# A change to a kernel

A Trainium2 kernel in Tile. Each change is traced through the code before it is run; then its result is given, and at the end why.

## The kernel

This version passes the check below. Parts that the changes do not touch are left out, as marked.

~~~python
from contextlib import ExitStack
import concourse.bass as bass
import concourse.tile as tile
from concourse import mybir
from concourse.masks import make_identity
from concourse._compat import with_exitstack
F32 = mybir.dt.float32
BF16 = mybir.dt.bfloat16
AF = mybir.ActivationFunctionType
ALU = mybir.AluOpType
PSUM = bass.MemoryType.PSUM
DRAM = bass.MemoryType.DRAM
P = 128
L = 512
NEG = -3.0e38
OFF = -1.0e30
EXP_LN = "natural_log_exp_and_others"
class InOrder:
    def __init__(self, tc, engine):
        self.tc, self.engine = tc, engine
    def __getattr__(self, name):
        f = getattr(self.engine, name)
        return lambda *args, **kw: self.tc.keep_in_program_order(f(*args, **kw))
def bc(ap, shape):
    return ap.to_broadcast(list(shape))
@with_exitstack
def conv_attn_hybrid(ctx: ExitStack, tc: tile.TileContext, x, w_in, conv_w, conv_b, w_xproj, w_dt, b_dt,
                     a_log, d_param, w_out, w_kv, q_proj, gate_w, gate_b, weight1, weight2, out):
    nc = tc.nc
    NB, C, HH, WW = x.shape
    T = HH * WW
    NBLK = T // L
    NCH = T // P
    DI = w_in.shape[1] // 2
    NH2 = DI // P
    R, N = w_dt.shape[0], a_log.shape[1]
    NX = R + 2 * N
    KC = conv_w.shape[1]
    HD = q_proj.shape[0]
    E = gate_w.shape[0]
    HID = weight1.shape[2]
    NHB = HID // P
    O = weight2.shape[2]
    GC = C // 32
    assert C == P and O == P and NH2 == 2 and T % L == 0 and 2 * E == P and NB % 2 == 0
    x_f = x.rearrange("b c h w -> b c (h w)")
    out_f = out.rearrange("b c h w -> b c (h w)")
    dram = ctx.enter_context(tc.tile_pool(name="dram", bufs=1, space=DRAM))
    t2_d = dram.tile([NB, C, T], F32, name="t2_d")
    g_d = dram.tile([NB // 2, P, T], F32, name="g_d")
    const = ctx.enter_context(tc.tile_pool(name="const", bufs=1))
    ident = const.tile([P, P], F32, name="ident")
    make_identity(nc, ident)
    ones = const.tile([P, P], F32, name="ones")
    nc.gpsimd.memset(ones, 1.0)
    mean_w = const.tile([P, P], F32, name="mean_w")
    nc.gpsimd.memset(mean_w, 1.0 / C)
    eps = const.tile([P, 1], F32, name="eps")
    nc.gpsimd.memset(eps, 1e-5)
    def chunk_mean(ps, src, blk):
        m = ps.tile([P, L], F32, tag="ps", name="mean_ps")
        nc.tensor.matmul(m, mean_w, src[:, bass.ts(blk, L)], start=True, stop=True)
        return m
    def token_rstd(act, ps, acc, pool, src):
        var = acc.tile([P, L], F32, tag="acc", name="var_ps")
        for blk in range(NBLK):
            m = chunk_mean(ps, src, blk)
            cen = pool.tile([P, L], F32, tag="cen", name="cen_s")
# ... lines 69 to 73 left out
        rstd = pool.tile([P, NCH], F32, tag="rstd", name="rstd")
# ... lines 75 to 77 left out
    def layer_norm(ps, pool, dst, src, rstd, blk):
        m = chunk_mean(ps, src, blk)
        nc.vector.tensor_tensor(dst, src[:, bass.ts(blk, L)], m, ALU.subtract)
        diag = pool.tile([P, L // P, P], F32, tag="diag", name="diag")
        for c in range(L // P):
            k = blk * (L // P) + c
            nc.gpsimd.tensor_scalar(diag[:, c, :], ident, rstd[:, k : k + 1], None, ALU.mult)
        r = ps.tile([P, L], F32, tag="ps", name="rstd_ps")
        nc.tensor.matmul(r, ones, diag.rearrange("p c t -> p (c t)"), start=True, stop=True)
        nc.vector.tensor_tensor(dst, dst, r, ALU.mult)
    with ExitStack() as st:
        wp = st.enter_context(tc.tile_pool(name="wp", bufs=1))
        ps = st.enter_context(tc.tile_pool(name="ps", bufs=3, space=PSUM))
        acc = st.enter_context(tc.tile_pool(name="acc", bufs=1, space=PSUM))
        yps = st.enter_context(tc.tile_pool(name="yps", bufs=1, space=PSUM))
        bps = st.enter_context(tc.tile_pool(name="bps", bufs=1, space=PSUM))
        PE, DVE, ACT, POOL, SP = (InOrder(tc, e) for e in (nc.tensor, nc.vector, nc.scalar, nc.gpsimd, nc.sync))
        cmat = wp.tile([P, P], F32, name="cmat")
        nc.vector.tensor_tensor(cmat, ident, mean_w, ALU.subtract)
        identb = wp.tile([P, P], BF16, name="identb")
        nc.vector.tensor_copy(identb, ident)
        maskb = wp.tile([P, P], BF16, name="maskb")
        gmat = wp.tile([P, P], F32, name="gmat")
# ... lines 101 to 106 left out
        wc = wp.tile([P, KC, DI], F32, name="wc")
        wz = wp.tile([P, DI], F32, name="wz")
        wx = wp.tile([P, NH2, NX], F32, name="wx")
        wdt = wp.tile([R, DI], F32, name="wdt")
        wo = wp.tile([P, NH2, C], F32, name="wo")
        a_neg = wp.tile([P, NH2, N], F32, name="a_neg")
        cb = wp.tile([P, NH2], F32, name="cb")
        bdt = wp.tile([P, NH2], F32, name="bdt")
        dpar = wp.tile([P, NH2], F32, name="dpar")
        wk = wp.tile([P, HD, P], F32, name="wk")
        wv = wp.tile([P, HD, P], F32, name="wv")
        q1 = wp.tile([P, 4, 2, 32], F32, name="q1")
        e1 = wp.tile([P, L // P * 4, 2, 32], F32, name="e1")
        lh = [wp.tile([P, L], F32, name=f"lh{u}") for u in range(2)]
        rh = wp.tile([P, 4, L], F32, name="rh")
        carry = wp.tile([P, L // P, P], F32, name="carry")
        negc = wp.tile([P, 1], F32, name="negc")
# ... lines 124 to 148 left out
        with tc.tile_pool(name="prep", bufs=1) as prep:
            mask = prep.tile([P, P], F32, name="mask")
# ... lines 151 to 154 left out
            wxs = prep.tile([P, DI], F32, name="wxs")
            nc.sync.dma_start(wxs, w_in[:, :DI])
            cw = prep.tile([P, DI, KC], F32, name="cw")
# ... lines 158 to 160 left out
            qn = prep.tile([HD, P], F32, name="qn")
            nc.sync.dma_start(qn, q_proj)
            qt_ps = ps.tile([P, L], F32, tag="ps", name="qt_ps")
# ... lines 164 to 166 left out
            kvn = prep.tile([P, HD, 2, C], F32, name="kvn")
            nc.sync.dma_start(kvn, w_kv.rearrange("(h d two) c -> d h two c", h=HD, two=2))
            for j, dst in ((0, wk), (1, wv)):
                for g in range(HD // 4):
                    tp = ps.tile([P, 4, P], F32, tag="ps", name="kvt_ps")
                    for h in range(4):
                        nc.tensor.transpose(tp[:, h, :], kvn[:, 4 * g + h, j, :], ident)
                    nc.vector.tensor_copy(dst[:, bass.ts(g, 4), :], tp)
        xp = st.enter_context(tc.tile_pool(name="xp", bufs=2))
        xbp = st.enter_context(tc.tile_pool(name="xbp", bufs=2))
        mp = st.enter_context(tc.tile_pool(name="mp", bufs=2))
        m1 = st.enter_context(tc.tile_pool(name="m1", bufs=1))
        dap = st.enter_context(tc.tile_pool(name="dap", bufs=9))
        hp_ = st.enter_context(tc.tile_pool(name="hp", bufs=2))
        bcp = st.enter_context(tc.tile_pool(name="bcp", bufs=4))
        tmp = st.enter_context(tc.tile_pool(name="tmp", bufs=5))
        vp_ = st.enter_context(tc.tile_pool(name="vp", bufs=L // P))
        a1 = st.enter_context(tc.tile_pool(name="a1", bufs=1))
        stp = st.enter_context(tc.tile_pool(name="stp", bufs=2))
        bcd = st.enter_context(tc.tile_pool(name="bcd", bufs=3, space=DRAM))
        NK = NB * NBLK
        blocks, gn, res, att = {}, {}, {}, {}
        def load_exp():
            tc.keep_in_program_order(nc.scalar.preload_act_table_set(EXP_LN))
        def softplus(out_, in_, bias):
            ACT.activation(out_, in_, AF.Softplus, bias=bias)
        def bank(name):
            return ps.tile([P, L], F32, tag="ps", name=name)
        def short(name):
            return tmp.tile([P, L], F32, tag="tmp", name=name)
        def gn_load(b, i):
            if i == 0:
                gn[b] = dict(stats=stp.tile([P, NBLK, 6], F32, tag="stats", name="stats"))
            t = short("xs")
            SP.dma_start(t, x_f[b, :, bass.ts(i, L)])
            gn[b]["t"] = t
        def gn_stats(b, i):
            DVE.bn_stats(gn[b]["stats"][:, i, :], gn[b]["t"])
        def gn_end(b):
            mv = stp.tile([P, 2], F32, tag="mv", name="mv")
            DVE.bn_aggr(mv, gn[b]["stats"].rearrange("p a b -> p (a b)"))
            gp = bank("gn_ps")
            PE.matmul(gp[:, 0:1], gmat, mv[:, 0:1], start=True, stop=True)
            gs = stp.tile([P, 4], F32, tag="gs", name="gs")
            DVE.tensor_copy(gs[:, 0:1], gp[:, 0:1])
            DVE.tensor_tensor(gs[:, 1:2], mv[:, 0:1], gs[:, 0:1], ALU.subtract)
            DVE.tensor_tensor(gs[:, 1:2], gs[:, 1:2], gs[:, 1:2], ALU.mult)
            DVE.tensor_tensor(gs[:, 1:2], gs[:, 1:2], mv[:, 1:2], ALU.add)
            gp2 = bank("gn_ps2")
            PE.matmul(gp2[:, 0:1], gmat, gs[:, 1:2], start=True, stop=True)
            ACT.activation(gs[:, 2:3], gp2[:, 0:1], AF.Ln, bias=eps)
            ACT.activation(gs[:, 3:4], gs[:, 2:3], AF.Exp, scale=-0.5)
            DVE.tensor_scalar(gs[:, 1:2], gs[:, 0:1], gs[:, 3:4], -1.0, ALU.mult, ALU.mult)
            gn[b]["gs"] = gs
        def load_block(k):
            b, i = divmod(k, NBLK)
            t = xbp.tile([P, KC - 1 + L], F32, tag="xb", name="xb")
            if i == 0:
                POOL.memset(t[:, : KC - 1], 0.0)
                SP.dma_start(t[:, KC - 1 :], x_f[b, :, :L])
            else:
                SP.dma_start(t, x_f[b, :, i * L - (KC - 1) : (i + 1) * L])
            blocks[k] = dict(k=k, b=b, i=i, xb=t)
        def norm_block(k):
            w = blocks[k]
            t, gs = w["xb"], gn[w["b"]]["gs"]
            t = t[:, KC - 1 :] if w["i"] == 0 else t
            ACT.activation(t, t, AF.Identity, bias=gs[:, 1:2], scale=gs[:, 3:4])
        def conv(k, a):
            w = blocks[k]
            pt = w[f"xs{a}"] = bank("xs_ps")
            for t in range(KC):
                PE.matmul(pt, wc[:, t, bass.ts(a, P)], w["xb"][:, t : t + L], start=(t == 0), stop=(t == KC - 1))
        def conv_silu(k):
            w = blocks[k]
            xc = w["xc"] = mp.tile([P, NH2, L], F32, tag="xc", name="xc")
            for a in range(NH2):
                ACT.activation(xc[:, a, :], w[f"xs{a}"], AF.Silu, bias=cb[:, a : a + 1])
        def gate_silu(k):
            w = blocks[k]
            z = w["z"] = m1.tile([P, NH2, L], F32, tag="z", name="z")
            for a in range(NH2):
                pt = bank("z_ps")
                PE.matmul(pt, wz[:, bass.ts(a, P)], w["xb"][:, KC - 1 :], start=True, stop=True)
                ACT.activation(z[:, a, :], pt, AF.Silu)
        def xproj(k):
            w = blocks[k]
            pt = bank("dbl_ps")
            for a in range(NH2):
                PE.matmul(pt[:NX, :], wx[:, a, :], w["xc"][:, a, :], start=(a == 0), stop=(a == NH2 - 1))
            dbl = w["dbl"] = m1.tile([NX, L], F32, tag="dbl", name="dbl")
            ACT.copy(dbl, pt[:NX, :])
            bcs = w["bcs"] = bcd.tile([2 * N, L], F32, tag="bcs", name="bcs")
            SP.dma_start(bcs, dbl[R:, :])
        def delta(k):
            w = blocks[k]
            d = w["delta"] = mp.tile([P, NH2, L], F32, tag="delta", name="delta")
            for a in range(NH2):
                pt = bank("dt_ps")
                PE.matmul(pt, wdt[:, bass.ts(a, P)], w["dbl"][:R, :], start=True, stop=True)
                softplus(d[:, a, :], pt, bdt[:, a : a + 1])
        def delta_x(k):
            w = blocks[k]
            du = w["du"] = m1.tile([P, NH2, L], F32, tag="du", name="du")
            DVE.tensor_tensor(du, w["delta"], w["xc"], ALU.mult)
        def skip(k):
            xc = blocks[k]["xc"]
            for a in range(NH2):
                ACT.activation(xc[:, a, :], xc[:, a, :], AF.Copy, scale=dpar[:, a : a + 1])
        def load_bc(k, n):
            w = blocks[k]
            t = w["bc", n] = bcp.tile([P, 2, L], F32, tag="bc", name="bct")
            SP.dma_start(t, w["bcs"][n : n + N + 1 : N, :].partition_broadcast(P))
        def decay(k, n):
            w = blocks[k]
            da = w["da", n] = dap.tile([P, NH2, L], F32, tag="da", name="da")
            for a in range(NH2):
                ACT.activation(da[:, a, :], w["delta"][:, a, :], AF.Exp, scale=a_neg[:, a, n : n + 1])
        def product(k, n):
            w = blocks[k]
            bx = w["bx"] = bps.tile([P, NH2, L], F32, tag="bx", name="bx")
            DVE.tensor_tensor(bx, w["du"], bc(w["bc", n][:, 0:1, :], [P, NH2, L]), ALU.mult)
        def scan(k, n):
            w = blocks[k]
            b, i = w["b"], w["i"]
            if n == 0 and i == 0:
                gn[b]["state"] = stp.tile([P, N, NH2], F32, tag="state", name="state")
            bt, da, bx = w.pop(("bc", n)), w["da", n], w.pop("bx")
            h = w["h", n] = hp_.tile([P, NH2, L], F32, tag="h", name="h")
            for a in range(NH2):
                DVE.tensor_tensor_scan(h[:, a, :], da[:, a, :], bx[:, a, :],
                                       0.0 if i == 0 else gn[b]["state"][:, n, a : a + 1], ALU.mult, ALU.add)
            POOL.tensor_tensor(da, h, bc(bt[:, 1:2, :], [P, NH2, L]), ALU.mult)
        def keep_state(k, n):
            w = blocks[k]
            h = w.pop(("h", n))
            if w["i"] < NBLK - 1:
                ACT.copy(gn[w["b"]]["state"][:, n, :], h[:, :, L - 1])
        def add_y(k, n):
            w = blocks[k]
            if n < 0:
                w["y"] = yps.tile([P, L // P, DI], F32, tag="y", name="y_ps")
                src = w["xc"]
            else:
                src = w.pop(("da", n))
            for c in range(L // P):
                for a in range(NH2):
                    PE.matmul(w["y"][:, c, bass.ts(a, P)], src[:, a, bass.ts(c, P)], ident,
                              start=(n < 0 and c % 2 == 0 and a == 0), stop=(n == N - 1),
                              is_transpose=True, skip_group_check=True)
        def take_y(k):
            w = blocks[k]
            yt = w["yt"] = m1.tile([P, L // P, DI], F32, tag="yt", name="yt")
            for c in range(0, L // P, 2):
                ACT.copy(yt[:, c : c + 2, :], w["y"][:, c : c + 2, :])
        def turn_y(k):
            w = blocks[k]
            for a in range(NH2):
                yb = w[f"yb{a}"] = bank("yb_ps")
                for c in range(L // P):
                    PE.transpose(yb[:, bass.ts(c, P)], w["yt"][:, c, bass.ts(a, P)], ident)
        def gate(k):
            w = blocks[k]
            for a in range(NH2):
                DVE.tensor_tensor(w["z"][:, a, :], w[f"yb{a}"], w["z"][:, a, :], ALU.mult)
        def out_proj(k):
            w = blocks[k]
            w["o"] = bank("o_ps")
            for a in range(NH2):
                PE.matmul(w["o"], wo[:, a, :], w["z"][:, a, :], start=(a == 0), stop=(a == NH2 - 1))
        def load_residual(b):
            res[b] = xp.tile([P, T], F32, tag="xt", name="xt")
            SP.dma_start(res[b], x_f[b])
        def set_aside(k):
            w = blocks[k]
            o = short("o")
            ACT.copy(o, w["o"])
            w["o"] = o
        def residual(k):
            w = blocks.pop(k)
            J = L // HH
            xv = res[w["b"]].rearrange("p (i j) -> p j i", j=WW)[:, w["i"] * J : (w["i"] + 1) * J, :]
            DVE.tensor_tensor(xv, xv, w["o"].rearrange("p (j i) -> p j i", j=J), ALU.add)
        def where(m):
            b, i = divmod(m, NBLK)
            return b, i, res[b][:, bass.ts(i, L)]
        def ln_center(m):
            b, i, xs = where(m)
            s = att[m] = dict(cen=bank("cen_ps"))
            PE.matmul(s["cen"], cmat, xs, start=True, stop=True)
        def ln_square(m):
            s = att[m]
            s["sq"] = short("sq")
            ACT.activation(s["sq"], s["cen"], AF.Square)
        def ln_scale(m):
            s = att[m]
            var = bank("var_ps")
            PE.matmul(var, mean_w, s.pop("sq"), start=True, stop=True)
            s["rstd"] = short("rstd")
            ACT.activation(s["rstd"], var, AF.Ln, bias=eps)
            ACT.activation(s["rstd"], s["rstd"], AF.Exp, scale=-0.5)
        def ln_apply(m):
            s = att[m]
            s["xn"] = a1.tile([P, L], F32, tag="xn", name="xn")
            DVE.tensor_tensor(s["xn"], s.pop("cen"), s.pop("rstd"), ALU.mult)
        def key(m, h):
            s = att[m]
            kp = bank("k_ps")
            PE.matmul(kp, wk[:, h, :], s["xn"], start=True, stop=True)
            s["kt", h] = short("kt")
            ACT.activation(s["kt", h], kp, AF.Silu)
        def score(m, g):
            s = att[m]
            if g == 0:
                s["s"] = acc.tile([P, L], F32, tag="acc", name="s_ps")
            for j in range(4):
                PE.matmul(s["s"][32 * j : 32 * j + 32, :], q1[:, j, g, :], s.pop(("kt", 4 * g + j)),
                          start=(g == 0), stop=(g == 1))
        def score_max(m):
            b, i = divmod(m, NBLK)
            s = att[m]
            if i == 0:
                gn[b]["mx"] = stp.tile([P, 1], F32, tag="mx0", name="mx0")
                gn[b]["den"] = stp.tile([P, 1], F32, tag="den0", name="den0")
            s["e"] = a1.tile([P, L], F32, tag="e", name="e", bufs=2)
            mx = s["mx"] = a1.tile([P, L], F32, tag="mx", name="mx")
            DVE.tensor_tensor_scan(mx, bc(negc, [P, L]), s["s"], NEG if i == 0 else gn[b]["mx"], ALU.max, ALU.max)
            DVE.tensor_copy(gn[b]["mx"], mx[:, L - 1 : L])
            DVE.tensor_tensor(s["e"], s["s"], mx, ALU.subtract)
        def spread_weights(m):
            s = att[m]
            for u in range(2):
                for q in range(2):
                    r = 64 * u + 32 * q
                    SP.dma_start(lh[u][64 * u + 2 * q : 64 * u + 2 * q + 2, :], s["e"][r : r + 2, :])
        def score_exp(m):
            s = att[m]
            ACT.activation(s["e"], s["e"], AF.Exp)
        def score_sum(m):
            b, i = divmod(m, NBLK)
            s = att[m]
            DVE.tensor_tensor_scan(s["mx"], bc(ones[:, 0:1], [P, L]), s["e"], 0.0 if i == 0 else gn[b]["den"],
                                   ALU.mult, ALU.add)
            DVE.tensor_copy(gn[b]["den"], s["mx"][:, L - 1 : L])
        def turn_weights(m):
            s = att[m]
            et = bank("et_ps")
            for c in range(L // P):
                PE.transpose(et[:, bass.ts(c, P)], s["e"][:, bass.ts(c, P)], ident)
            etv = et.rearrange("p (n q) -> p n q", q=32)[:, :, 0:2]
            ACT.copy(e1.rearrange("p n g q -> p n (g q)")[:, :, 0::33], etv)
        def score_log(m):
            s = att[m]
            ACT.activation(s["mx"], s["mx"], AF.Ln)
            for u in range(2):
                for q in range(2):
                    r = 64 * u + 32 * q
                    SP.dma_start(rh[64 * u + 4 : 64 * u + 5, 2 * q : 2 * q + 2, :], s["mx"][r : r + 2, :])
            ACT.activation(s["e"], s.pop("mx"), AF.Exp, scale=-1.0)
        def value(m, c, g):
            s = att[m]
            if g == 0:
                s["v", c] = vp_.tile([P, HD, P], F32, tag="v", name="v")
            hs = bass.ts(g, 4)
            vp = ps.tile([P, 4, P], F32, tag="ps", name="v_ps")
            PE.matmul(vp.rearrange("p h d -> p (h d)"), s["xn"][:, bass.ts(c, P)],
                      wv[:, hs, :].rearrange("p h d -> p (h d)"), start=True, stop=True)
            ACT.activation(s["v", c][:, hs, :], vp, AF.Silu)
        def weights(m, c):
            s = att[m]
            wm = s["wm", c] = a1.tile([P, 2, 2, 2, P], F32, tag="wm", name="wm", bufs=2)
            for u in range(2):
                rp = bank("w_ps")
                PE.matmul(rp, identb, bc(maskb.unsqueeze(1), [P, 4, P]), start=True, stop=False)
                PE.matmul(rp, lh[u][:, bass.ts(c, P)], rh[:, :, bass.ts(c, P)],
                          start=False, stop=True)
                ACT.activation(wm[:, u].rearrange("p q g t -> p (q g t)"), rp, AF.Exp)
        def attend(m, c):
            s = att[m]
            if c % 2 == 0:
                s["o"] = acc.tile([P, L], F32, tag="acc", name="ao_ps")
            cols, v, wm = bass.ts(c % 2, P), s.pop(("v", c)), s.pop(("wm", c))
            for h in range(HD):
                g, j = divmod(h, 4)
                PE.matmul(s["o"][:, cols], v[:, h, :], wm[:, j // 2, j % 2, g, :], start=(c % 2 == 0 and h == 0),
                          stop=(h == HD - 1), skip_group_check=True)
            cp = s["cp", c] = bank("carry_ps")
            for g in range(2):
                for j in range(4):
                    PE.matmul(cp[32 * j : 32 * j + 32, :P], e1[:, 4 * c + j, g, :], v[:, 4 * g + j, :],
                              start=(g == 0), stop=(g == 1))
        def carry_on(m, c):
            s = att[m]
            cp = s.pop(("cp", c))
            if m % NBLK == 0 and c == 0:
                DVE.tensor_copy(carry[:, 0, :], cp[:, :P])
            else:
                DVE.tensor_tensor(carry[:, c, :], carry[:, (c - 1) % 4, :], cp[:, :P], ALU.add)
        def attend_before(m, c):
            s = att[m]
            if m % NBLK or c:
                PE.matmul(s["o"][:, bass.ts(c % 2, P)], carry[:, (c - 1) % 4, :], s["e"][:, bass.ts(c, P)], start=False,
                          stop=True, skip_group_check=True)
        def finish(m, half):
            b, i, xs = where(m)
            s = att[m] if half == 0 else att.pop(m)
            xs = xs[:, bass.ts(half, L // 2)]
            DVE.scalar_tensor_tensor(xs, s["o"][:, : L // 2], 1.0 / HD, xs, ALU.mult, ALU.add)
            SP.dma_start(t2_d[b, :, i * L + half * (L // 2) : i * L + (half + 1) * (L // 2)], xs)
        LAG = NBLK + 1
        LEAD = 6
        order = [(k, n) for k in range(NK) for n in range(N)]
        made = 0
        def decays(k, n, count):
            nonlocal made
            for _ in range(count):
                if made < len(order) and made <= k * N + n + LEAD and order[made][0] in blocks \
                        and "delta" in blocks[order[made][0]]:
                    decay(*order[made])
                    made += 1
        for i in range(NBLK):
            gn_load(0, i)
            gn_stats(0, i)
        gn_load(1, 0)
        gn_stats(1, 0)
        load_exp()
        gn_end(0)
        load_block(0)
        norm_block(0)
        conv(0, 0)
        conv(0, 1)
        conv_silu(0)
        xproj(0)
        delta(0)
        delta_x(0)
        load_exp()
        for n in range(2):
            load_bc(0, n)
        decays(0, 0, 6)
        for k in range(NK + LAG + 1):
            b, i = divmod(k, NBLK)
            cur = k if k < NK else None
            prev = k - 1 if 0 <= k - 1 < NK else None
            nxt = k + 1 if k + 1 < NK else None
            m = k - LAG if LAG <= k < NK + LAG else None
            mp_ = k - LAG - 1 if k > LAG else None
            mn = k - LAG + 1 if 0 <= k - LAG + 1 < NK else None
            stat = divmod(k + 1 + NBLK, NBLK)
            stat = stat if stat[0] < NB else None
            def before(n):
                if n == 7 and m is not None:
                    score_sum(m)
            def beside(n):
                if n == 0:
                    if prev is not None:
                        add_y(prev, N - 2)
                    if m is not None:
                        key(m, 0), key(m, 1), key(m, 2)
                    if mp_ is not None:
                        finish(mp_, 0)
                if n == 1:
                    if prev is not None:
                        add_y(prev, N - 1)
                    if m is not None:
                        key(m, 3), key(m, 4)
                        score(m, 0)
                    if nxt is not None:
                        norm_block(nxt)
                    if cur is not None:
                        skip(cur)
                    if prev is not None:
                        take_y(prev)
                if n == 2:
                    if m is not None:
                        key(m, 5), key(m, 6), key(m, 7)
                    if prev is not None:
                        turn_y(prev)
                    if cur is not None:
                        add_y(cur, -1)
                if n == 3:
                    if m is not None:
                        score(m, 1)
                        score_max(m)
                    if prev is not None:
                        gate(prev)
                    if mp_ is not None:
                        weights(mp_, 2)
                if n == 4:
                    if mp_ is not None:
                        weights(mp_, 3)
                        attend(mp_, 2)
                if n == 5:
                    if m is not None:
                        spread_weights(m)
                    if prev is not None:
                        out_proj(prev)
                    if mp_ is not None:
                        attend(mp_, 3)
                        attend_before(mp_, 2)
                if n == 6:
                    if m is not None:
                        score_exp(m)
                    if mp_ is not None:
                        carry_on(mp_, 2)
                    if nxt is not None:
                        conv(nxt, 0)
                    if prev is not None:
                        set_aside(prev) if i == 1 else residual(prev)
                if n == 7:
                    if mp_ is not None:
                        attend_before(mp_, 3)
                    if nxt is not None:
                        conv(nxt, 1)
                    if mp_ is not None:
                        carry_on(mp_, 3)
                        finish(mp_, 1)
                    if nxt is not None:
                        conv_silu(nxt)
                if n == 8:
                    if cur is not None:
                        gate_silu(cur)
                    if m is not None:
                        turn_weights(m)
                    if nxt is not None:
                        xproj(nxt)
                if 8 <= n <= 10 and m is not None:
                    for x in ((0, 1), (2, 3, 4), (5, 6, 7))[n - 8]:
                        value(m, x // 2, x % 2)
                if n == 11:
                    if nxt is not None:
                        delta(nxt)
                    if mn is not None:
                        ln_center(mn)
                    load_exp()
                    if m is not None:
                        score_log(m)
                if n == 11 and i == 1 and prev is not None:
                    residual(prev)
                if n == 12:
                    if mn is not None:
                        ln_square(mn)
                        ln_scale(mn)
                    if m is not None:
                        weights(m, 0)
                if n == 13:
                    if m is not None:
                        weights(m, 1)
                        attend(m, 0)
                        attend_before(m, 0)
                if n == 14:
                    if mn is not None:
                        ln_apply(mn)
                    if m is not None:
                        attend(m, 1)
                        carry_on(m, 0)
                if n == 15 and m is not None:
                    attend_before(m, 1)
                    carry_on(m, 1)
            for n in range(N):
                before(n)
                if cur is not None:
                    if n == 0 and k:
                        delta_x(k)
                    product(cur, n)
                if n == 12 and stat is not None:
                    gn_stats(*stat)
                if n == 3:
                    load_exp()
                if 3 <= n <= 7:
                    decays(k, n, 2)
                beside(n)
                if n >= 11:
                    decays(k, n, 2)
                if cur is not None:
                    later = k * N + n + 2
                    if later < NK * N:
                        load_bc(*order[later])
                    scan(cur, n)
                    if n:
                        keep_state(cur, n - 1)
                if prev is not None and n == 0:
                    keep_state(prev, N - 1)
                if cur is not None and n >= 2:
                    add_y(cur, n - 2)
                if n == 0 and nxt is not None:
                    load_block(nxt)
                if n == 7 and i == 1 and cur is not None:
                    load_residual(b)
                if n == 8 and stat is not None:
                    gn_load(*stat)
                if n == 14 and stat is not None and stat[1] == NBLK - 1:
                    gn_end(stat[0])
    ff = ctx.enter_context(tc.tile_pool(name="ff", bufs=1))
    pooled = ff.tile([P, E, NB], F32, name="pooled")
    with ExitStack() as st:
        ps = st.enter_context(tc.tile_pool(name="rps", bufs=4, space=PSUM))
        acc = st.enter_context(tc.tile_pool(name="racc", bufs=1, space=PSUM))
        lps = st.enter_context(tc.tile_pool(name="lps", bufs=1, space=PSUM))
        big = st.enter_context(tc.tile_pool(name="big", bufs=1))
        tp_ = st.enter_context(tc.tile_pool(name="tp", bufs=2))
        rp_ = st.enter_context(tc.tile_pool(name="rp", bufs=2))
        gn = rp_.tile([E, C], F32, name="gn", bufs=1)
        nc.sync.dma_start(gn, gate_w)
        gt_ps = ps.tile([P, L], F32, tag="ps", name="gt_ps")
        nc.tensor.transpose(gt_ps[:, :E], gn, ident[:E, :E])
        gt = rp_.tile([P, E], F32, name="gt", bufs=1)
        nc.vector.tensor_copy(gt, gt_ps[:, :E])
        gb = rp_.tile([P, 1], F32, name="gb", bufs=1)
        for j in range(2):
            nc.sync.dma_start(gb[j * E : (j + 1) * E, :], gate_b.unsqueeze(1))
        for pr in range(NB // 2):
            xn2, rstd = [], []
            for j in range(2):
                t = tp_.tile([P, T], F32, tag=f"t{j}", name=f"t_{pr}_{j}")
# ... lines 681 to 685 left out
            lg = big.tile([P, T], F32, tag="lg", name="lg")
            for i in range(NBLK):
                lp = lps.tile([P, L], F32, tag="lp", name="lp")
# ... lines 689 to 693 left out
            top = rp_.tile([P, 8], F32, tag="top", name="top")
            nc.vector.max(top, lg)
            neg = rp_.tile([P, 1], F32, tag="neg", name="neg")
            nc.vector.tensor_scalar(neg, top[:, 0:1], -1.0, None, ALU.mult)
            g = big.tile([P, T], F32, tag="g", name="g")
            den = rp_.tile([P, 1], F32, tag="sden", name="sden")
            nc.scalar.activation(g, lg, AF.Exp, bias=neg, accum_out=den)
            nc.vector.reciprocal(den, den)
            rep = big.tile([P, T], F32, tag="rep", name="rep")
# ... lines 703 to 706 left out
            pl = [acc.tile([P, L], F32, tag=f"pl{j}", name=f"pl{j}") for j in range(2)]
            for k in range(NCH):
                tps = ps.tile([P, 4, P], F32, tag="ps", name="tps")
# ... lines 710 to 712 left out
                tt = rp_.tile([P, 3, P], F32, tag="tt", name="tt")
# ... lines 714 to 719 left out
    ot = ff.tile([P, NB, E], F32, name="ot")
    with ExitStack() as st:
        ps = st.enter_context(tc.tile_pool(name="eps", bufs=2, space=PSUM))
        wpool = st.enter_context(tc.tile_pool(name="ew", bufs=2))
        ep = st.enter_context(tc.tile_pool(name="ep", bufs=1))
        hp = st.enter_context(tc.tile_pool(name="hp", bufs=2))
        EG = 4
        b1n = ep.tile([E, HID], F32, name="b1n")
        nc.sync.dma_start(b1n, weight1[:, C, :])
        b2n = ep.tile([E, O], F32, name="b2n")
        nc.sync.dma_start(b2n, weight2[:, HID, :])
        b1t = ep.tile([P, E, NHB], F32, name="b1t")
        b2t = ep.tile([P, E], F32, name="b2t")
        for k in range(NHB):
            tp = ps.tile([P, L], F32, tag="ps", name="b1_ps")
            nc.tensor.transpose(tp[:, :E], b1n[:, bass.ts(k, P)], ident[:E, :E])
            nc.vector.tensor_copy(b1t[:, :, k], tp[:, :E])
        tp = ps.tile([P, L], F32, tag="ps", name="b2_ps")
        nc.tensor.transpose(tp[:, :E], b2n, ident[:E, :E])
        nc.vector.tensor_copy(b2t, tp[:, :E])
        for e0 in range(0, E, EG):
            w1 = wpool.tile([P, EG, HID], F32, tag="w1", name="w1")
            nc.sync.dma_start(w1, weight1[e0 : e0 + EG, :C, :].rearrange("e c h -> c e h"))
            w2 = wpool.tile([P, EG, NHB, O], F32, tag="w2", name="w2")
            for e in range(EG):
                nc.sync.dma_start(w2[:, e], weight2[e0 + e, :HID, :].rearrange("(k p) o -> p k o", p=P))
            hps = ps.tile([P, EG * NHB, NB], F32, tag="hps", name="hps")
# ... lines 747 to 750 left out
            hs = hp.tile([P, EG * NHB, NB], F32, tag="hs", name="hs")
# ... lines 752 to 754 left out
            ops = ps.tile([P, EG, NB], F32, tag="ops", name="ops")
# ... lines 756 to 761 left out
    with ExitStack() as st:
        ps = st.enter_context(tc.tile_pool(name="cps", bufs=4, space=PSUM))
        cp = st.enter_context(tc.tile_pool(name="cp", bufs=2))
        for pr in range(NB // 2):
            tp = ps.tile([P, L], F32, tag="ps", name="on_ps")
            nc.tensor.transpose(tp[:, :P], ot[:, 2 * pr : 2 * pr + 2, :].rearrange("p b e -> p (b e)"), ident)
            on = cp.tile([P, O], F32, tag="on", name="on")
            nc.vector.tensor_copy(on, tp[:, :P])
            g = cp.tile([P, T], F32, tag="g", name="gc")
            nc.sync.dma_start(g, g_d[pr])
            for j in range(2):
                b = 2 * pr + j
                t = cp.tile([P, T], F32, tag=f"t{j}", name=f"tc{j}")
                nc.sync.dma_start(t, t2_d[b])
                rows = slice(j * E, (j + 1) * E)
                for i in range(NBLK):
                    sl = bass.ts(i, L)
                    fp = ps.tile([P, L], F32, tag="ps", name="f_ps")
# ... lines 780 to 782 left out
_INS = ["x", "L0_conv_W_in", "L0_conv_conv_w", "L0_conv_conv_b", "L0_conv_W_xproj", "L0_conv_W_dt", "L0_conv_b_dt",
        "L0_conv_A_log", "L0_conv_D_param", "L0_conv_W_out", "L1_attn_W_kv", "L1_attn_q_proj", "L1_ffn_gate_w",
        "L1_ffn_gate_b", "L1_ffn_weight1", "L1_ffn_weight2"]
def kernel(**inputs):
# ... lines 787 to 793 left out
    for name in _INS:
        a = _np.ascontiguousarray(inputs[name])
        arrays[f"in_{name}_dram"] = a
        args.append(nc.dram_tensor(f"in_{name}_dram", a.shape, _mybir.dt.from_np(a.dtype), kind="ExternalInput").ap())
    args.append(nc.dram_tensor("out_0_dram", inputs["x"].shape, _mybir.dt.float32, kind="ExternalOutput").ap())
# ... lines 799 to 803 left out
~~~

## The check

Each version is built for the chip and then run in the instruction-level simulator with its race detector on. The run must end, and the outputs must be finite and agree with the reference within bounds. A version can fail by a data race, a semaphore race, a deadlock, NaN or inf, wrong values, a read of memory that it has not written, or a refusal by the build. The simulator fills memory that was never written with NaN and refuses most reads of bytes that still belong to an earlier tile. Tile gives a tile its slot at its first write; tiles of one tag take their slots in the order in which the code first writes them, while other ready work may be reordered; a deadlock over slots is found when the kernel is built.

## Change 1, to the kernel above

~~~diff
--- before.py
+++ after.py
@@ -178,7 +178,7 @@
         m1 = st.enter_context(tc.tile_pool(name="m1", bufs=1))
         dap = st.enter_context(tc.tile_pool(name="dap", bufs=9))
         hp_ = st.enter_context(tc.tile_pool(name="hp", bufs=2))
-        bcp = st.enter_context(tc.tile_pool(name="bcp", bufs=4))
+        bcp = st.enter_context(tc.tile_pool(name="bcp", bufs=5))
         tmp = st.enter_context(tc.tile_pool(name="tmp", bufs=5))
         vp_ = st.enter_context(tc.tile_pool(name="vp", bufs=L // P))
         a1 = st.enter_context(tc.tile_pool(name="a1", bufs=1))
@@ -256,8 +256,10 @@
                 PE.matmul(pt[:NX, :], wx[:, a, :], w["xc"][:, a, :], start=(a == 0), stop=(a == NH2 - 1))
             dbl = w["dbl"] = m1.tile([NX, L], F32, tag="dbl", name="dbl")
             ACT.copy(dbl, pt[:NX, :])
-            bcs = w["bcs"] = bcd.tile([2 * N, L], F32, tag="bcs", name="bcs")
-            SP.dma_start(bcs, dbl[R:, :])
+        def store_bc(k):
+            w = blocks[k]
+            w["bcs"] = bcd.tile([2 * N, L], F32, tag="bcs", name="bcs")
+            SP.dma_start(w["bcs"], w["dbl"][R:, :])
         def delta(k):
             w = blocks[k]
             d = w["delta"] = mp.tile([P, NH2, L], F32, tag="delta", name="delta")
@@ -286,7 +288,7 @@
             w = blocks[k]
             bx = w["bx"] = bps.tile([P, NH2, L], F32, tag="bx", name="bx")
             DVE.tensor_tensor(bx, w["du"], bc(w["bc", n][:, 0:1, :], [P, NH2, L]), ALU.mult)
-        def scan(k, n):
+        def scan(k, n, between):
             w = blocks[k]
             b, i = w["b"], w["i"]
             if n == 0 and i == 0:
@@ -294,6 +296,8 @@
             bt, da, bx = w.pop(("bc", n)), w["da", n], w.pop("bx")
             h = w["h", n] = hp_.tile([P, NH2, L], F32, tag="h", name="h")
             for a in range(NH2):
+                if a:
+                    between(n)
                 DVE.tensor_tensor_scan(h[:, a, :], da[:, a, :], bx[:, a, :],
                                        0.0 if i == 0 else gn[b]["state"][:, n, a : a + 1], ALU.mult, ALU.add)
             POOL.tensor_tensor(da, h, bc(bt[:, 1:2, :], [P, NH2, L]), ALU.mult)
@@ -316,7 +320,7 @@
                               is_transpose=True, skip_group_check=True)
         def take_y(k):
             w = blocks[k]
-            yt = w["yt"] = m1.tile([P, L // P, DI], F32, tag="yt", name="yt")
+            yt = w["yt"] = a1.tile([P, L // P, DI], F32, tag="wm", name="yt", bufs=2)
             for c in range(0, L // P, 2):
                 ACT.copy(yt[:, c : c + 2, :], w["y"][:, c : c + 2, :])
         def turn_y(k):
@@ -329,24 +333,32 @@
             w = blocks[k]
             for a in range(NH2):
                 DVE.tensor_tensor(w["z"][:, a, :], w[f"yb{a}"], w["z"][:, a, :], ALU.mult)
+        def tokens_of(w):
+            J = L // HH
+            return res[w["b"]].rearrange("p (i j) -> p j i", j=WW)[:, w["i"] * J : (w["i"] + 1) * J, :]
         def out_proj(k):
             w = blocks[k]
             w["o"] = bank("o_ps")
             for a in range(NH2):
-                PE.matmul(w["o"], wo[:, a, :], w["z"][:, a, :], start=(a == 0), stop=(a == NH2 - 1))
-        def load_residual(b):
-            res[b] = xp.tile([P, T], F32, tag="xt", name="xt")
-            SP.dma_start(res[b], x_f[b])
+                PE.matmul(w["o"], wo[:, a, :], w["z"][:, a, :], start=(a == 0), stop=(a == NH2 - 1 and w["i"] == 0))
+            if w["i"]:
+                PE.matmul(w["o"].rearrange("p (j i) -> p j i", j=L // HH), ident, tokens_of(w), start=False, stop=True)
+        def load_residual(b, part):
+            if part == 0:
+                res[b] = xp.tile([P, T], F32, tag="xt", name="xt")
+            SP.dma_start(res[b][:, bass.ts(part, T // 4)], x_f[b, :, bass.ts(part, T // 4)])
         def set_aside(k):
             w = blocks[k]
             o = short("o")
             ACT.copy(o, w["o"])
             w["o"] = o
-        def residual(k):
+        def add_aside(k):
             w = blocks.pop(k)
-            J = L // HH
-            xv = res[w["b"]].rearrange("p (i j) -> p j i", j=WW)[:, w["i"] * J : (w["i"] + 1) * J, :]
-            DVE.tensor_tensor(xv, xv, w["o"].rearrange("p (j i) -> p j i", j=J), ALU.add)
+            xv = tokens_of(w)
+            DVE.tensor_tensor(xv, xv, w["o"].rearrange("p (j i) -> p j i", j=L // HH), ALU.add)
+        def put_back(k):
+            w = blocks.pop(k)
+            ACT.copy(tokens_of(w), w["o"].rearrange("p (j i) -> p j i", j=L // HH))
         def where(m):
             b, i = divmod(m, NBLK)
             return b, i, res[b][:, bass.ts(i, L)]
@@ -358,12 +370,14 @@
             s = att[m]
             s["sq"] = short("sq")
             ACT.activation(s["sq"], s["cen"], AF.Square)
+        def ln_var(m):
+            s = att[m]
+            s["var"] = bank("var_ps")
+            PE.matmul(s["var"], mean_w, s.pop("sq"), start=True, stop=True)
         def ln_scale(m):
             s = att[m]
-            var = bank("var_ps")
-            PE.matmul(var, mean_w, s.pop("sq"), start=True, stop=True)
             s["rstd"] = short("rstd")
-            ACT.activation(s["rstd"], var, AF.Ln, bias=eps)
+            ACT.activation(s["rstd"], s.pop("var"), AF.Ln, bias=eps)
             ACT.activation(s["rstd"], s["rstd"], AF.Exp, scale=-0.5)
         def ln_apply(m):
             s = att[m]
@@ -418,11 +432,14 @@
         def score_log(m):
             s = att[m]
             ACT.activation(s["mx"], s["mx"], AF.Ln)
+            ACT.activation(s["e"], s["mx"], AF.Exp, scale=-1.0)
+        def spread_log(m):
+            s = att[m]
+            mx = s.pop("mx")
             for u in range(2):
                 for q in range(2):
                     r = 64 * u + 32 * q
-                    SP.dma_start(rh[64 * u + 4 : 64 * u + 5, 2 * q : 2 * q + 2, :], s["mx"][r : r + 2, :])
-            ACT.activation(s["e"], s.pop("mx"), AF.Exp, scale=-1.0)
+                    SP.dma_start(rh[64 * u + 4 : 64 * u + 5, 2 * q : 2 * q + 2, :], mx[r : r + 2, :])
         def value(m, c, g):
             s = att[m]
             if g == 0:
@@ -474,13 +491,13 @@
             DVE.scalar_tensor_tensor(xs, s["o"][:, : L // 2], 1.0 / HD, xs, ALU.mult, ALU.add)
             SP.dma_start(t2_d[b, :, i * L + half * (L // 2) : i * L + (half + 1) * (L // 2)], xs)
         LAG = NBLK + 1
-        LEAD = 6
+        LEAD, LEAD_BC = 5, 3
         order = [(k, n) for k in range(NK) for n in range(N)]
         made = 0
-        def decays(k, n, count):
+        def decays(k, n, count, lead=LEAD):
             nonlocal made
             for _ in range(count):
-                if made < len(order) and made <= k * N + n + LEAD and order[made][0] in blocks \
+                if made < len(order) and made <= k * N + n + lead and order[made][0] in blocks \
                         and "delta" in blocks[order[made][0]]:
                     decay(*order[made])
                     made += 1
@@ -489,18 +506,20 @@
             gn_stats(0, i)
         gn_load(1, 0)
         gn_stats(1, 0)
+        load_block(0)
+        load_block(1)
         load_exp()
         gn_end(0)
-        load_block(0)
         norm_block(0)
         conv(0, 0)
         conv(0, 1)
         conv_silu(0)
         xproj(0)
+        store_bc(0)
         delta(0)
         delta_x(0)
         load_exp()
-        for n in range(2):
+        for n in range(LEAD_BC):
             load_bc(0, n)
         decays(0, 0, 6)
         for k in range(NK + LAG + 1):
@@ -513,29 +532,33 @@
             mn = k - LAG + 1 if 0 <= k - LAG + 1 < NK else None
             stat = divmod(k + 1 + NBLK, NBLK)
             stat = stat if stat[0] < NB else None
-            def before(n):
+            def between(n):
                 if n == 7 and m is not None:
                     score_sum(m)
+                if n == 15 and nxt is not None:
+                    delta_x(nxt)
             def beside(n):
                 if n == 0:
+                    if mp_ is not None:
+                        attend_before(mp_, 1)
                     if prev is not None:
                         add_y(prev, N - 2)
                     if m is not None:
                         key(m, 0), key(m, 1), key(m, 2)
+                if n == 1:
                     if mp_ is not None:
                         finish(mp_, 0)
-                if n == 1:
                     if prev is not None:
                         add_y(prev, N - 1)
                     if m is not None:
                         key(m, 3), key(m, 4)
                         score(m, 0)
+                    if prev is not None:
+                        take_y(prev)
                     if nxt is not None:
                         norm_block(nxt)
                     if cur is not None:
                         skip(cur)
-                    if prev is not None:
-                        take_y(prev)
                 if n == 2:
                     if m is not None:
                         key(m, 5), key(m, 6), key(m, 7)
@@ -546,23 +569,24 @@
                 if n == 3:
                     if m is not None:
                         score(m, 1)
-                        score_max(m)
                     if prev is not None:
                         gate(prev)
                     if mp_ is not None:
                         weights(mp_, 2)
                 if n == 4:
+                    if m is not None:
+                        score_max(m)
                     if mp_ is not None:
                         weights(mp_, 3)
-                        attend(mp_, 2)
-                if n == 5:
-                    if m is not None:
-                        spread_weights(m)
                     if prev is not None:
                         out_proj(prev)
+                if n == 5:
                     if mp_ is not None:
+                        attend(mp_, 2)
                         attend(mp_, 3)
                         attend_before(mp_, 2)
+                    if prev is not None:
+                        set_aside(prev) if i == 1 else put_back(prev)
                 if n == 6:
                     if m is not None:
                         score_exp(m)
@@ -570,66 +594,63 @@
                         carry_on(mp_, 2)
                     if nxt is not None:
                         conv(nxt, 0)
-                    if prev is not None:
-                        set_aside(prev) if i == 1 else residual(prev)
                 if n == 7:
                     if mp_ is not None:
                         attend_before(mp_, 3)
                     if nxt is not None:
                         conv(nxt, 1)
+                        conv_silu(nxt)
                     if mp_ is not None:
                         carry_on(mp_, 3)
+                if n == 8:
+                    if mp_ is not None:
                         finish(mp_, 1)
-                    if nxt is not None:
-                        conv_silu(nxt)
-                if n == 8:
-                    if cur is not None:
-                        gate_silu(cur)
                     if m is not None:
                         turn_weights(m)
                     if nxt is not None:
                         xproj(nxt)
+                if n == 9:
+                    if cur is not None:
+                        gate_silu(cur)
                 if 8 <= n <= 10 and m is not None:
                     for x in ((0, 1), (2, 3, 4), (5, 6, 7))[n - 8]:
                         value(m, x // 2, x % 2)
+                if n == 10 and mn is not None:
+                    ln_center(mn)
+                    ln_square(mn)
                 if n == 11:
+                    if mn is not None:
+                        ln_var(mn)
                     if nxt is not None:
                         delta(nxt)
+                    load_exp()
                     if mn is not None:
-                        ln_center(mn)
-                    load_exp()
+                        ln_scale(mn)
                     if m is not None:
                         score_log(m)
-                if n == 11 and i == 1 and prev is not None:
-                    residual(prev)
+                    if i == 1 and prev is not None:
+                        add_aside(prev)
                 if n == 12:
                     if mn is not None:
-                        ln_square(mn)
-                        ln_scale(mn)
+                        ln_apply(mn)
+                if n == 13:
                     if m is not None:
                         weights(m, 0)
-                if n == 13:
+                if n == 14:
                     if m is not None:
                         weights(m, 1)
                         attend(m, 0)
                         attend_before(m, 0)
-                if n == 14:
-                    if mn is not None:
-                        ln_apply(mn)
+                if n == 15:
+                    if stat is not None:
+                        gn_stats(*stat)
                     if m is not None:
                         attend(m, 1)
                         carry_on(m, 0)
-                if n == 15 and m is not None:
-                    attend_before(m, 1)
-                    carry_on(m, 1)
+                        carry_on(m, 1)
             for n in range(N):
-                before(n)
                 if cur is not None:
-                    if n == 0 and k:
-                        delta_x(k)
                     product(cur, n)
-                if n == 12 and stat is not None:
-                    gn_stats(*stat)
                 if n == 3:
                     load_exp()
                 if 3 <= n <= 7:
@@ -638,23 +659,31 @@
                 if n >= 11:
                     decays(k, n, 2)
                 if cur is not None:
-                    later = k * N + n + 2
+                    later = k * N + n + LEAD_BC
                     if later < NK * N:
                         load_bc(*order[later])
-                    scan(cur, n)
+                    scan(cur, n, between)
                     if n:
                         keep_state(cur, n - 1)
+                else:
+                    between(n)
                 if prev is not None and n == 0:
                     keep_state(prev, N - 1)
                 if cur is not None and n >= 2:
                     add_y(cur, n - 2)
-                if n == 0 and nxt is not None:
-                    load_block(nxt)
-                if n == 7 and i == 1 and cur is not None:
-                    load_residual(b)
+                if n == 4 and m is not None:
+                    spread_weights(m)
+                if 7 <= n <= 10 and i == 1 and cur is not None:
+                    load_residual(b, n - 7)
+                if n == 8 and nxt is not None:
+                    store_bc(nxt)
                 if n == 8 and stat is not None:
                     gn_load(*stat)
-                if n == 14 and stat is not None and stat[1] == NBLK - 1:
+                if n == 10 and k + 2 < NK:
+                    load_block(k + 2)
+                if n == 11 and m is not None:
+                    spread_log(m)
+                if n == 15 and stat is not None and stat[1] == NBLK - 1:
                     gn_end(stat[0])
     ff = ctx.enter_context(tc.tile_pool(name="ff", bufs=1))
     pooled = ff.tile([P, E, NB], F32, name="pooled")
~~~

### Trace

1. Hunks in order.
- `bcp` goes from 4 to 5 bufs. Each slot is [P,2,512] F32, so +4096 B per partition.
- `xproj` loses the DRAM store, which becomes `store_bc` (tag `bcs`, `bufs=3`, in DRAM).
- `scan` takes a `between` callback, run between the two scan halves.
- `yt` moves from `m1` to `a1` tag `wm` (2 slots).
- `tokens_of` is new. `out_proj` adds an identity matmul of the residual when `w["i"]` is nonzero. `load_residual` splits into four quarters. `residual` becomes `add_aside` and `put_back`.
- `ln_var` is split from `ln_scale`; `spread_log` is split from `score_log`.
- `LEAD` becomes 5 and `LEAD_BC` 3. The prologue loads blocks 0 and 1 early.
- The per-n schedule is reordered: `attend_before(mp_, 1)`, `finish`, `score_max`, `conv_silu`, `gate_silu`, `ln_*`, `weights`, `gn_stats`, `load_block`, `load_residual`.

2. Space. `yt` is 4*256*4 = 4096 B and `wm` is 2*2*2*128*4 = 4096 B, so the `wm` slots keep their size. `m1` loses 4096 B and `bcp` gains 4096 B. The net is zero.

3. Is `yt` in the `wm` rotation safe? First writes run wm(m,0) n=13, wm(m,1) n=14, yt n=1, wm(mp_,2) n=3, wm(mp_,3) n=4. yt needs wm(m,0), last read by `attend(m, 0)` at n=14. wm(mp_,2) needs wm(m,1), read at n=15. wm(mp_,3) needs yt, read by `turn_y` at n=2. The next wm(m,0) needs wm 2, read at n=5. Every reader precedes the writer that needs its slot.

4. Does the residual get added twice for the set-aside block? `set_aside(prev) if i == 1` uses the current i, so prev has `w["i"]` = 0. In `out_proj` the stop flag is then true at a=1 and there is no identity matmul; `add_aside` adds it once at n=11, after the four quarter loads at n=7..10. Other blocks add through PE and `put_back` only copies. The last block of a batch is put back at n=5 of the next batch's i=0, and `ln_center(mn)` reads at n=10. The values are right.
Operands: `w["o"]` viewed [P,J,HH] matches `tokens_of`, 512 columns, one bank, moving operand in SBUF. ACT reads PSUM and writes SBUF, which is legal.

5. `xb`, 2 slots: `load_block(k + 2)` at the end of n=10 needs block k's slot, whose last reader is `gate_silu(cur)` at n=9. Blocks 0 and 1 fill both slots in the prologue, and k=0 loads block 2. `norm_block(0)` still follows both `load_block(0)` and `gn_end(0)`. This closes.

6. `acc`, one slot: ao_ps from n=14 is completed by `attend_before(mp_, 1)` at n=0 and read by `finish(mp_, 0)` at the head of n=1, before `score(m, 0)`. s_ps is last read by `score_max` at n=4, before `attend(mp_, 2)` at n=5. The second ao_ps ends at `finish(mp_, 1)`, n=8; the next acc tile is at n=14. This order also holds.

7. `ps`, 3 banks. n=4..5: o_ps, carry 2, carry 3, then the copy frees o_ps before conv at n=6. `carry_on(mp_, 2)` frees one for `conv(nxt, 1)`. At n=11, cen and var are held and delta's two tiles pass through the third bank, each freed by its softplus. No PE instruction waits on something behind itself here.

8. `tmp`, 5 slots. At n=11: o, the group-norm xs, sq, then rstd; at most four. At n=1 five kt tiles are live, xs having been released by `gn_stats` at n=15. It fits.

9. `du`, one slot: `delta_x(nxt)` runs inside `scan(cur, 15)`, after `product(cur, 15)` read the old du. `w["delta"]` and `w["xc"]` of nxt exist from n=11 and n=7. `load_bc` for nxt begins at n=13, after `store_bc(nxt)` at n=8. `mx` is read by `spread_log` at n=11 and rewritten at the next n=4.

10. `xt`, 2 slots in `xp`. Does `load_residual(b, 0)` come after the last reader of `res[b-2]`? It runs at k = b*NBLK + 1, at the tail of n=7. The last accesses to `res[b-2]` are `finish(mp_, 1)` on block (b-1)*NBLK - 1. With `mp_ = k - LAG - 1` and LAG = NBLK + 1, that block is reached at k = (b-1)*NBLK - 1 + NBLK + 2 = b*NBLK + 1: the same iteration. Before the change `finish(mp_, 1)` stood at n=7 inside `beside`, ahead of the load at that n's tail. After it, `if n == 8: if mp_ is not None: finish(mp_, 1)` comes one step later than the part-0 load.

11. Worked at b=2. k = 2*NBLK+1, mp_ = NBLK-1, batch 0. At n=7, `res[2] = xp.tile(...)` and `SP.dma_start(res[b][...])` is its first write, the third tile of tag `xt`, so it needs the slot of res[0]; res[1] is still in use. res[0] is released only after its DVE update and the store `SP.dma_start(t2_d[...], xs)` at n=8. Both DMAs go through `InOrder` on SP, so the store cannot be scheduled ahead of the load. The load waits for the slot, and the slot waits for a store behind the load: a cycle.

12. Does it need a third batch? b=0 and b=1 take the two free slots, so NB must exceed 2; NB is even and its value is not printed. The passing code sets block 0's output aside and loads the residual only at i=1, n=7, exactly behind the last `finish` of batch b-2. That delay serves slot reuse in `xp` and would have no purpose with two batches, so NB of 4 or more is very likely.

13. Weighing: the other moved pieces close. The `xt` slot cycle of step 11 is certain on every schedule once NB is at least 4 and is met at build. Only a two-batch input would avoid it. The forecast is a deadlock over slots.

Verdict before the run: it deadlocks (chance of passing: 7 in 100).

### Result

The version deadlocked.

~~~text
DeadlockException: Deadlock detected!
Tile xt_9070 (needed by I-9071, InstDMACopy from kernel.py::23) is waiting for a slot of tag 'xt' (without tag= or offset=, a tile's tag is its name) of pool 'xp' (bufs=2); all of that tag's slots are held by xt_4128, xt_895.
If the tiles on a line above must be live at the same time, raise bufs= for their tag or give some of them another tag.
  line 828, in kernel: with _tile.TileContext(nc) as tc:
~~~

## Trying a fix

Steps 10 and 11 found this fault. The message's xt_9070 is the third `xt` tile, `xp` has bufs=2, and xt_4128 and xt_895 hold both slots. The load at n=7 precedes `finish(mp_, 1)`, moved to n=8. That call must run at n=7.

~~~diff
--- before.py
+++ after.py
@@ -603,7 +603,6 @@
                     if mp_ is not None:
                         carry_on(mp_, 3)
+                        finish(mp_, 1)
                 if n == 8:
-                    if mp_ is not None:
-                        finish(mp_, 1)
                     if m is not None:
                         turn_weights(m)
~~~

The last update and store of `res[b-2]` now come before the part-0 load at the tail of n=7, so the slot frees. All quarters still land before `add_aside` at n=11. The finish follows `attend_before(mp_, 3)`, which completes its sum, and no space is added. The remaining risk is a second fault that this deadlock hid, in the reordered banks or `tmp` slots; a recount finds none, so a pass is likely. Chance of passing: 90 in 100.

The patched version passed the check.

The run confirms that `finish(mp_, 1)` at n=7 cures the deadlock and that no second fault hid behind it; the patched version was not run on a chip. It gives up only that call's move to n=8. "That call must run at n=7" is too strong: with both DMAs in order on SP and two `xt` slots, it has to precede the load, so the quarter loads could instead start behind n=8, with `add_aside` after the last quarter.

## Why change 1 failed

The deciding rule is the slot rule stated with the check, by which a tile takes its slot at its first write, together with the code's `keep_in_program_order`, which holds both DMAs on SP in the order written.

Before the change, `finish(mp_, 1)` ran in `beside` at n=7 and the load at that n's tail, so the store came first.

On a chip. The build stops while the instructions are being ordered, so no program exists and nothing reaches a chip.

The trace in hindsight. Steps 10 and 11 decided it, and both hold: they place the last `finish` of the old batch and the third `xt` load in one iteration, with both DMAs in order on SP. Step 12 rested on a guess, since NB is not printed; a third `xt` tile waiting on two held slots shows NB above 2, and the assertion `NB % 2 == 0` then makes it at least 4. The patched version keeps the slot, bank and scratch orders that steps 3 to 9 closed, except that the second ao_ps of step 6 now ends at n=7, one step earlier and still before the next acc tile at n=14.

To carry over. When a change moves the last use of a rotating tile or splits its reload in a program-ordered schedule, compute the iteration and sub-step of both for the first reuse, and check that the last use and its store are issued before the new tile's first write on the same queue.
